# A change to a kernel

A Trainium2 kernel in raw Bass. Each change is traced through the code before it is run; then its result is given, and at the end why.

## The inputs

From the reference program:

~~~python
kernel_name = 'mk_flamingo_gated_d1_seqx_r2_16b317'
~~~

The reference program's inputs, by name, type and shape:

~~~text
x: float32 [16, 256, 1024]
ctx_1024: float32 [16, 256, 512]
mask_Bx1x2048_ff1: float32 [16, 1, 1024]
mask_Bx1x1024_ff1: float32 [16, 1, 512]
g_xattn: float32 [1]
g_ffn: float32 [1]
L0_xattn_wq: float32 [256, 256]
L0_xattn_bq: float32 [256]
L0_xattn_wk: float32 [256, 256]
L0_xattn_bk: float32 [256]
L0_xattn_wv: float32 [256, 256]
L0_xattn_bv: float32 [256]
L0_xattn_wo: float32 [256, 256]
L0_xattn_bo: float32 [256]
L0_xattn_gamma: float32 [256]
L0_xattn_beta: float32 [256]
L0_ffn_w1: float32 [1024, 1024]
L0_ffn_w3: float32 [1024, 1024]
L0_ffn_w2: float32 [1024, 1024]
L0_ffn_wr: float32 [8, 1024]
~~~

## The kernel

This version passes the check below. Parts that the changes do not touch are left out, as marked.

~~~python
from contextlib import ExitStack
import concourse.bass as bass
from concourse import mybir
ALU = mybir.AluOpType
ACT = mybir.ActivationFunctionType
AX = mybir.AxisListType
F32 = mybir.dt.float32
F16 = mybir.dt.float16
BF16 = mybir.dt.bfloat16
I32 = mybir.dt.int32
U32 = mybir.dt.uint32
RMAX = bass.bass_isa.ReduceOp.max
P = 128
NB = 16
S = 256
T = 1024
TC = 512
HD = 32
NE = 8
CH = S // P
TT = T // P
CT = TC // P
PAIRS = NB // 2
TOK = 2 * S
FT = T // P
KT = TOK // P
GROUPS = FT + 2 * KT
STAGES = 15
EPS = 1e-5
SCORE = 1.0 / float(S // 8 ** 0.5)
XS = 1024.0
WS = 1024.0
TS = 64.0
MS = 8.0
SMALL = 16 * 15
W1_TR = range(3, 7)
ROUTER_FIRST = (7, 8, 9)
ROUTER = (6, 7, 8)
H1S = 2.0 ** -16
H2S = 2.0 ** -16
def build(nc, a, out):
    ctx = ExitStack()
    def sb(name, shape, dt=F32):
        return ctx.enter_context(nc.sbuf_tensor(name, shape, dt))
    def sem(name):
        return ctx.enter_context(nc.semaphore(name))
    def need(eng, s, count):
        if isinstance(count, int) and count <= 0:
            return
        eng.wait_ge(s, count)
# ... lines 51 to 54 left out
    def first_pair(j):
        return isinstance(j, int) and j == 0
    def token_stages(j):
        return (12, 14) if first_pair(j) else (13, 14)
    with ctx:
# ... lines 60 to 68 left out
        h1_lo = sb("h1_lo", [P, FT, TOK], F16)
# ... lines 70 to 85 left out
        bv_b = act_t[:, 1, S:2 * S].rearrange("p (c n) -> p c n", c=CH)
# ... lines 87 to 96 left out
        wqk_hi = sb("wqk_hi", [P, CH, 2 * S], F16)
        wqk_lo = sb("wqk_lo", [P, CH, 2 * S], F16)
# ... lines 99 to 101 left out
        bv_hi = sb("bv_hi", [P, CH, P], F16)
        bv_lo = sb("bv_lo", [P, CH, P], F16)
        wr_t = sb("wr_t", [P, FT, 2 * NE], F16)
        acc = sb("acc", [P, FT, 2 * NE])
        ident = sb("ident", [P, P])
# ... lines 107 to 118 left out
        mvc = sb("mvc", [P, 8, 2])
        co = sb("co", [P, 4, 2])
        co2 = sb("co2", [P, 4, 2])
        coc = sb("coc", [P, 5, 8])
# ... lines 123 to 125 left out
        tg = sb("tg", [P, 2])
        wsum = sb("wsum", [P, 2, FT])
        sc = sb("sc", [P, 4, 4])
        ms = sb("ms", [P, 2, 4])
# ... lines 130 to 142 left out
        gts = sb("gts", [P, KT, 2 * NE], F16)
        acs = qkb_b[:, 0:FT * NE].rearrange("p (f n) -> p f n", f=FT)
        wrs = x_hi[0:NE, 0].rearrange("p c t -> p (c t)").bitcast(F32)
        out8 = x_lo[0:NE, 0].rearrange("p c t -> p (c t)").bitcast(F32)
        bank = [ctx.enter_context(nc.psum_tensor(f"bank{n}", [P, 512], F32)) for n in range(8)]
        att = bank[0:4]
        fbk = bank[4:6]
        rbk, abk = bank[6], bank[7]
        wbk = bank[4:8]
        x_in = [sem(f"x_in{b}") for b in range(2)]
        out_done = [sem(f"out_done{b}") for b in range(2)]
        y_in = [sem(f"y_in{b}") for b in range(2)]
        names = """mrow_in w1a_in w1b_in w3a_in w3b_in small_in
            ident_set s_zero sc_zero w_rows w_max w_all w_clamp w_bits w_scale w_tr w_hi w_lo wr_tr wr_hi wr_lo
            ws_stat ws_mv ws_var ws_rstd ws_coef ws_norm ws_tr ws_copy ws_lo
            mask_tr mask_copy mask_sq tg_set gcol_set bias_set fs_part fs_set
# ... lines 159 to 168 left out
        sm = {n: sem(n) for n in names}
# ... lines 170 to 172 left out
        wn = ub[:, 0, :].rearrange("p (w n) -> p w n", w=8)
        ws = ub[:, 1, :].rearrange("p (w n) -> p w n", w=8)
        msk = act_t[:, 0, 0:P]
        mskc = act_t[0:NB * CT, 0, P:2 * P]
        vrow = act_t[0:6, 0, 2 * P:3 * P]
        vcol = act_t[:, 1, 0:6]
        graw = act_t[:, 1, 8:10]
        smalls = [(wn[:, 2 * n:2 * n + 2, :], a[w].rearrange("(c p) n -> p c n", p=P))
                  for n, w in enumerate(("wq", "wk", "wv", "wo"))]
        smalls += [(wrs, a["wr"]), (msk, a["mask"].rearrange("q o (t p) -> (q o t) p", p=P)),
                   (mskc, a["mask_cond"].rearrange("q o (t p) -> (q o t) p", p=P)),
                   (qkb_b[:, 0:S], a["bq"].partition_broadcast(P)), (qkb_b[:, S:2 * S], a["bk"].partition_broadcast(P)),
                   (bo_b[:, :], a["bo"].partition_broadcast(P)),
# ... lines 186 to 193 left out
        def _(sp):
            def load_x(j):
                for b in range(2):
                    need(sp, out_done[b], 16 * j)
                    need(sp, sm["xs2_ready"], 2 * j + b - 1)
                    sp.dma_start(xa[b], xd[2 * j + b]).then_inc(x_in[b], 16)
            def load_y(j, b):
                need(sp, sm["e_mm"], TT * (2 * j + b - 1))
                sp.dma_start(ya[b], yd[2 * j + b]).then_inc(y_in[b], 16)
            def load_mask(q):
                need(sp, sm["xpre_ready"], q)
                sp.dma_start(mrow[:, :], a["mask"][q, 0, :].partition_broadcast(P)).then_inc(sm["mrow_in"], 16)
            def store(j):
                for b in range(2):
                    q = 2 * j + b
                    need(sp, sm["x2_ready"], 4 * q + 4)
                    sp.dma_start(od[q], xa[b]).then_inc(out_done[b], 16)
            def pair(j, last=False):
                load_x(j)
                load_mask(2 * j + 1)
                if not last:
                    load_y(j + 1, 0)
                    load_mask(2 * j + 2)
                    load_y(j + 1, 1)
                store(j)
            load_x(0)
            for dst, src in smalls[8:]:
                sp.dma_start(dst, src).then_inc(sm["small_in"], 16)
            for b in range(2):
                sp.dma_start(ya[b], yd[b]).then_inc(y_in[b], 16)
            load_mask(0)
            sp.wait_ge(sm["small_in"], SMALL)
            for w, dst in (("w1", w1n), ("w3", w3n)):
                for k in range(FT):
# ... lines 228 to 246 left out
        def _(pool):
# ... lines 248 to 260 left out
            def coefs(q, mvt, cot, n, eps, scale, what, used, mask=None):
                s_mv, s_var, s_rstd, s_coef = (sm[what + x] for x in ("_mv", "_var", "_rstd", "_coef"))
                pool.wait_ge(s_mv, q + 1)
                if used is not None:
                    need(pool, *used)
                pool.tensor_tensor(cot[:, 1, 0:n], mvt[:, 0:n, 0], minus[:, 0:n], ALU.mult)
                pool.tensor_scalar(cot[:, 0, 0:n], mvt[:, 0:n, 1], eps, scale ** -2, ALU.add, ALU.mult)\
                    .then_inc(s_var, 1)
                pool.wait_ge(s_var, q + 1)
                if mask is None:
                    pool.tensor_tensor(cot[:, 2, 0:n], cot[:, 0, 0:n], nhalf[:, 0:n], ALU.pow).then_inc(s_rstd, 1)
                else:
                    pool.tensor_tensor(cot[:, 4, 0:n], cot[:, 0, 0:n], nhalf[:, 0:n], ALU.pow)\
                        .then_inc(sm["cn_mask"], 1)
                    pool.wait_ge(sm["cn_mask"], q + 1)
                    pool.tensor_tensor(cot[:, 2, 0:n], cot[:, 4, 0:n], mask, ALU.mult).then_inc(s_rstd, 1)
                pool.wait_ge(s_rstd, q + 1)
                pool.tensor_tensor(cot[:, 3, 0:n], cot[:, 1, 0:n], cot[:, 2, 0:n], ALU.mult).then_inc(s_coef, 1)
            def largest(n, k):
                pool.wait_ge(sm["w_max"], n + 1)
                pool.partition_all_reduce(sc[:, k, 1:2], sc[:, k, 0:1], P, RMAX).then_inc(sm["w_all"], 1)
            def y_largest(j, n):
                pool.wait_ge(sm["y_max"], 2 * j + 2)
                pool.tensor_tensor(pspare[:, :], minus[:, 0:1], minus[:, 0:1], ALU.mult)
                pool.partition_all_reduce(ms[:, 1, 0:n], ms[:, 0, 0:n], P, RMAX).then_inc(sm["y_all"], 1)
            def ln1(q):
                coefs(q, mv, co, CH, EPS, XS, "ln1", (sm["xs_ready"], q))
            def x_low(q, b):
                pool.wait_ge(sm["xhi_ready"], q + 1)
                pool.tensor_tensor(x_lo[:, b], xs[b], x_hi[:, b], ALU.subtract).then_inc(sm["xlo_ready"], 1)
            def add_beta(q, b, c):
                for n in (2 * c, 2 * c + 1):
                    h = slice(TC * (n % 2), TC * (n % 2) + TC)
                    if n == 0:
                        pool.wait_ge(sm["mrow_in"], 16 * (q + 1))
                        pool.wait_ge(sm["xs_ready"], q + 1)
                        pool.wait_ge(sm["gcol_set"], 1)
                        need(pool, sm["xpre_ready"], q)
# ... lines 299 to 303 left out
                    pool.tensor_tensor(xa[b][:, c, h], xa[b][:, c, h], mtmp[:, :], ALU.add)\
                        .then_inc(sm["mtmp_step" if n < 3 else "xpre_ready"], 1)
            def attention(j, s, jn=None):
                if s == 1 and first_pair(j):
                    largest(1, 0)
                if s == 12 and jn is not None:
                    y_largest(jn, 2)
                if s in (3, 4) and not first_pair(j):
                    ln1(2 * j + s - 3)
                if s in (2, 3):
                    b = s - 2
                    pool.wait_ge(sm["sm_copy"], 2 * j + b + 1)
                    pool.tensor_tensor(u[b], bo_b[:, :].unsqueeze(1).broadcast_to([P, TT, S]),
                                       m1c[:, b, :].unsqueeze(2).broadcast_to([P, TT, S]), ALU.mult)\
                        .then_inc(sm["ub_part"], 1)
                if s in (5, 6):
                    x_low(2 * j + s - 5, s - 5)
                if s in (1, 2) and first_pair(j):
                    add_beta(s - 1, s - 1, 0)
                    add_beta(s - 1, s - 1, 1)
                if s in (7, 8):
                    b, q = s - 7, 2 * j + s - 7
                    if s == 7 and not first_pair(j):
                        add_beta(q, b, 0)
                    coefs(q, mvc, coc, TT, EPS * XS * XS, 1.0, "cn", (sm["v_ready"], TT * q), m1c[:, b, :])
                    if s == 8 and not first_pair(j):
                        add_beta(q, b, 0)
                    if not first_pair(j):
                        add_beta(q, b, 1)
                if s in (10, 11):
                    b, q = s - 10, 2 * j + s - 10
                    coefs(q, mv2, co2, CH, EPS, XS, "ln2", (sm["xs2_ready"], q))
            ln1(0)
            ln1(1)
            coefs(0, mvc, coc, 8, EPS, 1.0, "ws", None)
            pool.wait_ge(sm["w_max"], 1)
            y_largest(0, 4)
            for s in range(STAGES):
                attention(0, s, 1)
            largest(2, 1)
            with pool.Fori(0, PAIRS - 2) as i:
                for s in range(STAGES):
                    attention(i + 1, s, i + 2)
# ... lines 347 to 349 left out
        def _(pe):
            def prepare():
                pe.wait_ge(sm["ident_set"], 1)
                pe.wait_ge(sm["small_in"], SMALL)
                pe.transpose(fbk[0][:, 0:P], msk, ident[:, :])
                pe.transpose(fbk[0][:, P:P + NB * CT], mskc, ident[0:NB * CT, 0:NB * CT])
                pe.transpose(fbk[0][:, 2 * P:2 * P + 6], vrow, ident[0:6, 0:6]).then_inc(sm["mask_tr"], 1)
                for d in range(FT):
                    last = pe.transpose(fbk[1][:, NE * d:NE * d + NE], wrs[:, P * d:P * d + P], ident[0:NE, 0:NE])
                last.then_inc(sm["wr_tr"], 1)
                pe.wait_ge(sm["ws_norm"], 8)
                for n in range(3):
                    for r in range(4):
                        w, o, c = (r // 2, r % 2, n) if n < 2 else (3, r % 2, r // 2)
                        last = pe.transpose(att[n][:, P * r:P * r + P], ws[:, 2 * w + o, P * c:P * c + P], ident[:, :])
                    last.then_inc(sm["ws_tr"], 1)
                pe.wait_ge(sm["ws_copy"], 3)
                pe.wait_ge(sm["ws_lo"], 2)
                pe.wait_ge(sm["wv_lo_set"], 1)
                pe.wait_ge(sm["bv_lo_set"], 1)
            def weight(i):
                src, n = (w1n, w3n)[i // 16], i % 16
                if i == 0:
                    pe.wait_ge(sm["mask_copy"], 1)
                    pe.wait_ge(sm["wr_lo"], 1)
                if n == 0:
                    for half in "ab":
                        pe.wait_ge(sm[f"w{1 + 2 * (i // 16)}{half}_in"], 64)
                need(pe, sm["w_lo"], i - 3 if i < 16 else i - 1)
                bk = wbk[i % 4] if i < 16 else wbk[2 + i % 2]
                for r in range(4):
                    last = pe.transpose(bk[:, P * r:P * r + P], src[:, n // 2, 4 * (n % 2) + r, :], ident[:, :])
                last.then_inc(sm["w_tr"], 1)
            def project(q, b, t):
                if t == 0:
# ... lines 385 to 408 left out
                    mm = pe.matmul(att[3][:, S * g:S * g + S], sblk[:, b, g, :], wo_t[:, g, :], start=True, stop=True)
                mm.then_inc(sm["t1_mm"], 1)
            def times_value(q, b):
                pe.wait_ge(sm["t1_evac"], q + 1)
                need(pe, *((sm["sm_copy"], q + 2) if b == 0 else (sm["mt_lo"], q)))
                parts = ((wv_hi, t1_hi), (wv_hi, t1_lo), (wv_lo, t1_hi))
                for c in range(CH):
# ... lines 416 to 464 left out
            def attention(j, s, d):
                b = s % 2
                if s == 0 and d in (4, 5, 6, 7):
                    project(2 * j, 0, (4, 5, 6, 7).index(d))
                elif s == 2 and d in (3, 4, 6, 7):
                    project(2 * j + 1, 1, (3, 4, 6, 7).index(d))
                elif s in (1, 3) and d == 2:
                    scores(2 * j + s // 2, s // 2)
                elif s in (3, 4) and d == 4:
                    out_times_scores(2 * j + s - 3, s - 3)
                elif (s, d) in ((4, 0), (5, 2)):
                    times_value(2 * j + s - 4, s - 4)
                elif s in (7, 8):
                    b = s - 7
                    long_product(2 * j + b, b, d)
                elif s in (10, 11) and d % 2 == 0:
                    attention_back(2 * j + b, b, d // 2)
                elif s in token_stages(j) and d % 2 == 0:
                    b = token_stages(j).index(s)
                    tokens_transposed(2 * j + b, b, d // 2)
# ... lines 485 to 561 left out
            for s in range(STAGES):
                if s in W1_TR:
                    for i in range(4):
                        weight(4 * (s - W1_TR[0]) + i)
                for d in range(FT):
                    attention(0, s, d)
            pe.wait_ge(sm["w_lo"], 16)
# ... lines 569 to 587 left out
        def _(act):
            def normed(q, b, c_, s_coef, s_done):
                act.wait_ge(s_coef, q + 1)
                for c in range(CH):
                    ins = act.activation(xs[b][:, c, :], xa[b][:, c, :], ACT.Identity,
                                         bias=c_[:, 3, c:c + 1], scale=c_[:, 2, c:c + 1])
                ins.then_inc(s_done, 1)
            for dst, src in smalls[:8]:
                act.dma_start(dst, src).then_inc(sm["small_in"], 16)
            for b in range(2):
                normed(b, b, co, sm["ln1_coef"], sm["xs_ready"])
            act.wait_ge(sm["small_in"], SMALL)
            act.activation(tg[:, :], graw, ACT.Tanh).then_inc(sm["tg_set"], 1)
            act.wait_ge(sm["ws_coef"], 1)
            for n in range(8):
                act.activation(ws[:, n, :], wn[:, n, :], ACT.Identity, bias=coc[:, 3, n:n + 1], scale=coc[:, 2, n:n + 1])\
                    .then_inc(sm["ws_norm"], 1)
            for n in range(3):
                act.wait_ge(sm["ws_tr"], n + 1)
                if n < 2:
                    act.activation(wqk_hi[:, n, :], att[n][:, :], ACT.Copy, scale=WS).then_inc(sm["ws_copy"], 1)
                else:
                    act.activation(wo_t[:, :, :], att[n][:, :].rearrange("p (c n) -> p c n", c=CH), ACT.Copy)\
                        .then_inc(sm["ws_copy"], 1)
            act.wait_ge(sm["ws_norm"], 8)
            act.activation(wv_hi[:, :, :], ws[:, 4:6, :], ACT.Copy, scale=WS).then_inc(sm["wv_hi_set"], 1)
            act.wait_ge(sm["w_scale"], 1)
            act.wait_ge(sm["bias_set"], 1)
            act.activation(bv_hi[:, :, :], bv_b[:, :, :], ACT.Copy, scale=sc[:, 3, 2:3]).then_inc(sm["bv_hi_set"], 1)
            act.wait_ge(sm["wr_tr"], 1)
            act.activation(wr_t[:, :, 0:NE], fbk[1][:, 0:FT * NE].rearrange("p (d n) -> p d n", d=FT), ACT.Copy,
                           scale=sc[:, 2, 2:3]).then_inc(sm["wr_hi"], 1)
            def weight(i):
                dst, n, k = (w1_hi, w3_hi)[i // 16], i % 16, i // 16
                if n == 0:
                    act.wait_ge(sm["w_scale"], 2 + k)
                act.wait_ge(sm["w_tr"], 2 * (i // 2) + 2)
                bk = wbk[i % 4] if i < 16 else wbk[2 + i % 2]
                act.activation(dst[:, n // 2, 512 * (n % 2):512 * (n % 2) + 512], bk[:, :], ACT.Copy,
                               scale=sc[:, k, 2:3]).then_inc(sm["w_hi"], 1)
            def y_high(j, b):
                act.wait_ge(sm["y_scale"], j + 1)
                act.activation(y_hi[b], ya[b], ACT.Copy, scale=ysc[:, 1, b:b + 1]).then_inc(sm["y_hi_set"], 1)
            def attention(j, s):
                if s in (0, 2):
                    b, q = s // 2, 2 * j + s // 2
                    for t in range(CT):
                        act.wait_ge(sm["qk_evac"], CT * q + t + 1)
                        act.activation(qk[b][:, t, 0:S], qk[b][:, t, 0:S], ACT.Copy, scale=mcc[:, b, t:t + 1])\
                            .then_inc(sm["q_ready"], 1)
                if s in (1, 3):
                    q = 2 * j + s // 2
                    act.wait_ge(sm["sm_sub"], q + 1)
                    act.activation(dg[:, :, :], dg[:, :, :], ACT.Exp, scale=SCORE).then_inc(sm["sm_exp"], 1)
                if s in (4, 5):
                    b, q = s - 4, 2 * j + s - 4
                    act.wait_ge(sm["mt_mm"], q + 1)
                    act.activation(m_hi[:, b], att[2][:, :].rearrange("p (c n) -> p c n", c=CH), ACT.Copy,
                                   scale=MS / (WS * TS))\
                        .then_inc(sm["mt_hi"], 1)
                    act.wait_ge(sm["cb_mm"], q + 1)
                    act.activation(cb[:, b, :], att[3][:, 0:S], ACT.Copy, scale=fs[:, 4:5]).then_inc(sm["cb_evac"], 1)
                if s in (3, 4):
                    q = 2 * j + s - 3
                    act.wait_ge(sm["t1_mm"], q + 1)
                    act.activation(t1_hi[:, :, :], att[3][:, :].rearrange("p (c n) -> p c n", c=CH), ACT.Copy,
                                   scale=TS).then_inc(sm["t1_high"], 1)
                if s in (8, 9):
                    b, q = s - 8, 2 * j + s - 8
                    act.wait_ge(sm["cn_coef"], q + 1)
                    for t in range(TT):
                        act.activation(u[b][:, t, :], u[b][:, t, :], ACT.Identity, bias=coc[:, 3, t:t + 1],
                                       scale=coc[:, 2, t:t + 1]).then_inc(sm["v_ready"], 1)
                if s in token_stages(j):
                    b = token_stages(j).index(s)
                    q = 2 * j + b
                    for n in range(4):
                        act.wait_ge(sm["g_mm"], 4 * q + n + 1)
                        act.activation(xt_hi[:, 2 * n:2 * n + 2, S * b:S * b + S],
                                       att[n][:, :].rearrange("p (t n) -> p t n", t=2), ACT.Copy)\
                            .then_inc(sm["xt_hi_set"], 1)
                if s in (11, 12):
                    normed(2 * j + s - 11, s - 11, co2, sm["ln2_coef"], sm["xs2_ready"])
            def attention_late(j, s, jn=None):
                if s in (13, 14) and jn is not None:
                    y_high(jn, s - 13)
                if s in (4, 5) and not first_pair(j):
                    normed(2 * j + s - 4, s - 4, co, sm["ln1_coef"], sm["xs_ready"])
# ... lines 676 to 685 left out
            def gates(j):
                act.wait_ge(sm["rt_gap"], j + 1)
                act.activation(gd[:, 1, :], gd[:, 0, :], ACT.Exp, scale=fs[:, 2:3]).then_inc(sm["rt_exp"], 1)
# ... lines 689 to 701 left out
                    attention_late(ja, g - 1, jn)
                if g == (ROUTER_FIRST if w3 else ROUTER)[1]:
                    gates(j)
            def row_sums(k):
                for half in "ab":
                    act.wait_ge(sm[f"w{1 + 2 * k}{half}_in"], 64)
                for f in range(FT):
                    spoil = ((xt_hi, xt_lo), (h1_hi, h1_lo))[k][f // 4][:, 2 * (f % 4):2 * (f % 4) + 2, :]
                    spoil = spoil.rearrange("p a n -> p (a n)").rearrange("p (k c) -> p k c", k=FT)
                    act.activation(spoil.bitcast(BF16), (w1n, w3n)[k][:, :, f, :], ACT.Abs,
                                   accum_out=wsum[:, k, f:f + 1]).then_inc(sm["w_rows"], 1)
            for b in range(2):
                y_high(0, b)
            row_sums(0)
            for s in range(STAGES):
                if s in W1_TR:
                    for i in range(4):
                        weight(4 * (s - W1_TR[0]) + i)
                attention(0, s)
                attention_late(0, s, 1)
                if s in (4, 6):
                    b = (s - 4) // 2
                    act.wait_ge(sm["qk_mm"], CT * (b + 1))
                    act.activation(x_hi[:, b], xs[b], ACT.Copy).then_inc(sm["xhi_ready"], 1)
                if s == 6:
                    row_sums(1)
            act.wait_ge(sm["fs_set"], 1)
            for g in range(GROUPS):
                group(0, g, 1, w3=True, jn=2)
# ... lines 731 to 743 left out
        def _(dve):
            def carry():
                dve.memset(spare[:, :], 0.0)
            def y_largest(j, b):
                dve.wait_ge(y_in[b], 16 * (j + 1))
                dve.tensor_reduce(ms[:, 0, b:b + 1], ya[b], AX.XY, ALU.max, apply_absolute_value=True)\
                    .then_inc(sm["y_max"], 1)
            def y_scale(j):
                dve.wait_ge(sm["y_all"], j + 1)
                dve.tensor_scalar(ysc[:, 0, :], ms[:, 1, 0:2], 1e-30, None, ALU.max).then_inc(sm["y_clamp"], 1)
                dve.wait_ge(sm["y_clamp"], j + 1)
                si = ysc[:, :, :].bitcast(I32)
                dve.tensor_scalar(si[:, 0, :], si[:, 0, :], 0x7F800000, None, ALU.bitwise_and)\
                    .then_inc(sm["y_bits"], 1)
                dve.wait_ge(sm["y_bits"], j + 1)
                dve.tensor_scalar(si[:, 1, :], si[:, 0, :], -1.0, float(268 << 23), ALU.mult, ALU.add)
                dve.tensor_scalar(si[:, 2, :], si[:, 0, :], -float(24 << 23), None, ALU.add).then_inc(sm["y_scale"], 1)
            def y_low(j, b):
                dve.wait_ge(sm["y_hi_set"], 2 * j + b + 1)
                dve.scalar_tensor_tensor(out=y_lo[b], in0=ya[b], scalar=ysc[:, 1, b:b + 1], in1=y_hi[b],
                                         op0=ALU.mult, op1=ALU.subtract).then_inc(sm["y_split"], 1)
            def powers(n, ks, src):
                dve.tensor_scalar(sc[:, ks, 0], src, 1e-30, None, ALU.max).then_inc(sm["w_clamp"], 1)
                dve.wait_ge(sm["w_clamp"], n + 1)
                si = sc[:, ks, :].bitcast(I32)
                dve.tensor_scalar(si[:, :, 0], si[:, :, 0], 0x7F800000, None, ALU.bitwise_and)\
                    .then_inc(sm["w_bits"], 1)
                dve.wait_ge(sm["w_bits"], n + 1)
                dve.tensor_scalar(si[:, :, 2], si[:, :, 0], -1.0, float(268 << 23), ALU.mult, ALU.add)
                dve.tensor_scalar(si[:, :, 3], si[:, :, 0], -float(14 << 23), None, ALU.add)\
                    .then_inc(sm["w_scale"], 1)
                dve.wait_ge(sm["w_scale"], n + 1)
            def scale_of(n, k):
                dve.tensor_reduce(sc[:, k, 0:1], wsum[:, k, :], AX.X, ALU.max,
                                  apply_absolute_value=True).then_inc(sm["w_max"], 1)
                dve.wait_ge(sm["w_all"], n)
                powers(n, slice(k, k + 1), sc[:, k, 1:2])
            def prepare():
                dve.wait_ge(sm["small_in"], SMALL)
                for n in range(8):
                    ins = dve.bn_stats(bst2[:, n, :], wn[:, n, :])
                ins.then_inc(sm["ws_stat"], 1)
                dve.wait_ge(sm["ws_stat"], 1)
                for n in range(8):
                    ins = dve.bn_aggr(mvc[:, n, :], bst2[:, n, :])
                ins.then_inc(sm["ws_mv"], 1)
                dve.wait_ge(sm["mask_tr"], 1)
                dve.tensor_copy(vcol, fbk[0][:, 2 * P:2 * P + 6])
                dve.tensor_copy(mtab[:, :, 0:16], fbk[0][:, 0:P].rearrange("p (j n) -> p j n", j=PAIRS))
                dve.tensor_copy(mtab[:, :, 48:56], fbk[0][:, P:P + 64].rearrange("p (j n) -> p j n", j=PAIRS))\
                    .then_inc(sm["mask_copy"], 1)
                dve.wait_ge(sm["mask_copy"], 1)
                dve.tensor_tensor(mtab[:, :, 16:32], mtab[:, :, 0:16], mtab[:, :, 0:16], ALU.mult)
                dve.tensor_tensor(mtab[:, :, 48:56], mtab[:, :, 48:56], mtab[:, :, 48:56], ALU.mult)\
                    .then_inc(sm["mask_sq"], 1)
                dve.wait_ge(sm["mask_sq"], 1)
                dve.tensor_scalar(mtab[:, :, 32:48], mtab[:, :, 16:32], 1.0 / MS, None, ALU.mult)\
                    .then_inc(sm["mask_sq"], 1)
                dve.wait_ge(sm["mask_sq"], 2)
                dve.wait_ge(sm["tg_set"], 1)
                dve.tensor_scalar(gcol[:, :, :], vcol[:, 2:6].rearrange("p (a c) -> p a c", a=2),
                                  tg[:, 0:1], None, ALU.mult).then_inc(sm["gcol_set"], 1)
                dve.tensor_scalar(bo_b[:, :], bo_b[:, :], XS, None, ALU.mult)
                dve.wait_ge(sm["s_zero"], 1)
                for g in range(CH):
                    ins = dve.tensor_scalar(bv_b[:, g, :], bv_b[:, g, :], vcol[:, g:g + 1], None, ALU.mult)
                ins.then_inc(sm["bias_set"], 1)
                dve.wait_ge(sm["bias_set"], 1)
                dve.wait_ge(sm["sc_zero"], 1)
                dve.tensor_reduce(ms[0:NE, 0, 2:3], wrs, AX.X, ALU.max, apply_absolute_value=True)
                dve.tensor_reduce(ms[:, 0, 3:4], vcol[:, 0:CH], AX.X, ALU.max, apply_absolute_value=True)\
                    .then_inc(sm["w_max"], 1)
                for b in range(2):
                    y_largest(0, b)
                for n in range(2):
                    dve.wait_ge(sm["ws_copy"], n + 1)
                    dve.scalar_tensor_tensor(out=wqk_lo[:, n, :], in0=att[n][:, :], scalar=WS, in1=wqk_hi[:, n, :],
                                             op0=ALU.mult, op1=ALU.subtract).then_inc(sm["ws_lo"], 1)
                dve.wait_ge(sm["wv_hi_set"], 1)
                dve.scalar_tensor_tensor(out=wv_lo[:, :, :], in0=ws[:, 4:6, :], scalar=WS, in1=wv_hi[:, :, :],
                                         op0=ALU.mult, op1=ALU.subtract).then_inc(sm["wv_lo_set"], 1)
                y_scale(0)
                powers(0, slice(2, 4), ms[:, 1, 2:4])
                dve.tensor_scalar(fs[:, 4:5], sc[:, 3, 3:4], XS / TS, None, ALU.mult).then_inc(sm["cb_scale"], 1)
                dve.wait_ge(sm["bv_hi_set"], 1)
                dve.scalar_tensor_tensor(out=bv_lo[:, :, :], in0=bv_b[:, :, :], scalar=sc[:, 3, 2:3], in1=bv_hi[:, :, :],
                                         op0=ALU.mult, op1=ALU.subtract).then_inc(sm["bv_lo_set"], 1)
                dve.wait_ge(sm["wr_hi"], 1)
                dve.scalar_tensor_tensor(out=wr_t[:, :, NE:2 * NE],
                                         in0=fbk[1][:, 0:FT * NE].rearrange("p (d n) -> p d n", d=FT),
                                         scalar=sc[:, 2, 2:3], in1=wr_t[:, :, 0:NE], op0=ALU.mult, op1=ALU.subtract)\
                    .then_inc(sm["wr_lo"], 1)
            def weight_scale(k):
                dve.wait_ge(sm["w_rows"], FT * (k + 1))
                scale_of(1 + k, k)
                scales(k)
            def weight(i):
                (hi, lo), n, k = ((w1_hi, w1_lo), (w3_hi, w3_lo))[i // 16], i % 16, i // 16
                at = slice(512 * (n % 2), 512 * (n % 2) + 512)
                bk = wbk[i % 4] if i < 16 else wbk[2 + i % 2]
                dve.wait_ge(sm["w_hi"], i + 1)
                dve.scalar_tensor_tensor(out=lo[:, n // 2, at], in0=bk[:, :], scalar=sc[:, k, 2:3],
                                         in1=hi[:, n // 2, at], op0=ALU.mult, op1=ALU.subtract)\
                    .then_inc(sm["w_lo"], 1)
            def scales(k):
                if k == 0:
                    dve.tensor_scalar(fs[:, 0:1], sc[:, 0, 3:4], 0.5 / XS, None, ALU.mult)
                    dve.tensor_scalar(fs[:, 2:3], sc[:, 2, 3:4], 1.0 / XS, None, ALU.mult).then_inc(sm["fs_set"], 1)
                else:
                    dve.tensor_scalar(fs[:, 1:2], sc[:, 0, 3:4], sc[:, 1, 3:4], 1 / (4 * XS * H1S), ALU.mult, ALU.mult)\
                        .then_inc(sm["fs_part"], 1)
                    dve.wait_ge(sm["fs_part"], 1)
                    dve.tensor_scalar(fs[:, 3:4], fs[:, 1:2], tg[:, 1:2], 1 / H2S, ALU.mult, ALU.mult)\
                        .then_inc(sm["fs_set"], 1)
            def ln1(j, b):
                q = 2 * j + b
                dve.wait_ge(x_in[b], 16 * (j + 1))
                need(dve, sm[("ln2_mv", "ln1_mv")[b]], q)
                for n in range(4):
                    ins = dve.bn_stats(bst[:, n, :], xa[b][:, n // 2, TC * (n % 2):TC * (n % 2) + TC])
                ins.then_inc(sm["ln1_stat"], 1)
                dve.wait_ge(sm["ln1_stat"], q + 1)
                need(dve, sm["ln1_coef"], q)
                carry()
                for c in range(CH):
                    ins = dve.bn_aggr(mv[:, c, :], bst[:, 2 * c:2 * c + 2, :])
                ins.then_inc(sm["ln1_mv"], 1)
# ... lines 871 to 947 left out
            def masks(j):
                need(dve, sm["cn_coef"], 2 * j)
                need(dve, sm["q_ready"], 2 * CT * j)
                dve.tensor_copy(mcur[:, :], mtab[:, j, :]).then_inc(sm["mcur_set"], 1)
                dve.wait_ge(sm["mcur_set"], j + 1)
            def attention(j, s):
                if s in (0, 2):
                    b, q = s // 2, 2 * j + s // 2
                    for t in range(CT):
                        dve.wait_ge(sm["qk_mm"], CT * q + t + 1)
                        dve.scalar_tensor_tensor(out=qk[b][:, t, :], in0=att[t][:, :], scalar=ysc[:, 2, b:b + 1],
                                                 in1=qkb_b[:, :], op0=ALU.mult, op1=ALU.add).then_inc(sm["qk_evac"], 1)
                if s in (1, 3):
                    softmax(2 * j + s // 2, s // 2)
                if s == 4:
                    m_low(2 * j, 0)
                if s in (3, 4):
                    q = 2 * j + s - 3
                    dve.wait_ge(sm["t1_high"], q + 1)
                    dve.scalar_tensor_tensor(out=t1_lo[:, :, :], in0=att[3][:, :].rearrange("p (c n) -> p c n", c=CH),
                                             scalar=TS, in1=t1_hi[:, :, :], op0=ALU.mult, op1=ALU.subtract)\
                        .then_inc(sm["t1_evac"], 1)
                if s in (3, 4) and not first_pair(j):
                    ln1(j, s - 3)
                if s in (5, 6):
                    bias_tiles(2 * j + s - 5, s - 5)
                if s in (5, 6) and not first_pair(j):
                    x_high(2 * j + s - 5, s - 5)
                if s == 5:
                    m_low(2 * j + 1, 1)
                if s in (7, 8):
                    attention_out(2 * j + s - 7, s - 7)
                if s in (10, 11):
                    residual(2 * j + s - 10, s - 10)
                if s in token_stages(j):
                    b = token_stages(j).index(s)
                    q = 2 * j + b
                    for n in range(4):
                        dve.wait_ge(sm["xt_hi_set"], 4 * q + n + 1)
                        dve.tensor_tensor(xt_lo[:, 2 * n:2 * n + 2, S * b:S * b + S],
                                          att[n][:, :].rearrange("p (t n) -> p t n", t=2),
                                          xt_hi[:, 2 * n:2 * n + 2, S * b:S * b + S], ALU.subtract)\
                            .then_inc(sm["xt_lo_set"], 1)
            def y_next(j, s):
                if s in (10, 11):
                    y_largest(j, s - 10)
                if s == 13:
                    y_scale(j)
                if s == 14:
                    for b in range(2):
                        y_low(j, b)
# ... lines 999 to 1083 left out
                dve.wait_ge(sm["acc_ready"], PAIRS + 1 + h)
                dve.tensor_tensor(acs[:, blocks, :], acc[:, blocks, 0:NE], acc[:, blocks, NE:2 * NE], ALU.add)\
                    .then_inc(sm["acs_set"], 1)
            ln1(0, 0)
            ln1(0, 1)
            prepare()
            for b in range(2):
                y_low(0, b)
            masks(0)
            for s in range(STAGES):
                if s in W1_TR:
                    for i in range(4):
                        weight(4 * (s - W1_TR[0]) + i)
                attention(0, s)
                y_next(1, s)
                if s == 0:
                    weight_scale(0)
                if s == 12:
                    weight_scale(1)
            for g in range(GROUPS):
                group(0, g, 1, w3=True, jn=2)
# ... lines 1105 to 1121 left out
_INS = {"x": "x", "ctx": "ctx_1024", "mask": "mask_Bx1x2048_ff1", "mask_cond": "mask_Bx1x1024_ff1",
# ... lines 1123 to 1127 left out
def kernel(**inputs):
# ... lines 1129 to 1134 left out
    for short, name in _INS.items():
        v = _np.ascontiguousarray(inputs[name])
        arrays[f"in_{short}_dram"] = v
        aps[short] = nc.dram_tensor(f"in_{short}_dram", v.shape, _mybir.dt.from_np(v.dtype), kind="ExternalInput").ap()
    out = nc.dram_tensor("out_0_dram", (NB, S, T), _mybir.dt.from_np(_np.dtype("float32")), kind="ExternalOutput").ap()
# ... lines 1140 to 1143 left out
~~~

## The check

Each version is built for the chip and then run in the instruction-level simulator with its race detector on. The run must end, and the outputs must be finite and agree with the reference within bounds. A version can fail by a data race, a semaphore race, a deadlock, NaN or inf, wrong values, a read of memory that it has not written, or a refusal by the build. The simulator fills memory that was never written with NaN and refuses most reads of bytes that still belong to an earlier tile.

## Change 1, to the kernel above

~~~diff
--- before.py
+++ after.py
@@ -32,8 +32,8 @@
 WS = 1024.0
 TS = 64.0
 MS = 8.0
-SMALL = 16 * 15
-W1_TR = range(3, 7)
+SMALL = 16 * 11
+W1_TR = (4, 5, 6, 9)
 ROUTER_FIRST = (7, 8, 9)
 ROUTER = (6, 7, 8)
 H1S = 2.0 ** -16
@@ -152,7 +152,7 @@
         x_in = [sem(f"x_in{b}") for b in range(2)]
         out_done = [sem(f"out_done{b}") for b in range(2)]
         y_in = [sem(f"y_in{b}") for b in range(2)]
-        names = """mrow_in w1a_in w1b_in w3a_in w3b_in small_in
+        names = """wn_in mrow_in w1a_in w1b_in w3a_in w3b_in small_in
             ident_set s_zero sc_zero w_rows w_max w_all w_clamp w_bits w_scale w_tr w_hi w_lo wr_tr wr_hi wr_lo
             ws_stat ws_mv ws_var ws_rstd ws_coef ws_norm ws_tr ws_copy ws_lo
             mask_tr mask_copy mask_sq tg_set gcol_set bias_set fs_part fs_set
@@ -177,9 +177,9 @@
         vrow = act_t[0:6, 0, 2 * P:3 * P]
         vcol = act_t[:, 1, 0:6]
         graw = act_t[:, 1, 8:10]
-        smalls = [(wn[:, 2 * n:2 * n + 2, :], a[w].rearrange("(c p) n -> p c n", p=P))
-                  for n, w in enumerate(("wq", "wk", "wv", "wo"))]
-        smalls += [(wrs, a["wr"]), (msk, a["mask"].rearrange("q o (t p) -> (q o t) p", p=P)),
+        mats = [(wn[:, 2 * n:2 * n + 2, :], a[w].rearrange("(c p) n -> p c n", p=P))
+                for n, w in enumerate(("wq", "wk", "wv", "wo"))]
+        smalls = [(wrs, a["wr"]), (msk, a["mask"].rearrange("q o (t p) -> (q o t) p", p=P)),
                    (mskc, a["mask_cond"].rearrange("q o (t p) -> (q o t) p", p=P)),
                    (qkb_b[:, 0:S], a["bq"].partition_broadcast(P)), (qkb_b[:, S:2 * S], a["bk"].partition_broadcast(P)),
                    (bo_b[:, :], a["bo"].partition_broadcast(P)),
@@ -216,11 +216,11 @@
                     load_mask(2 * j + 2)
                     load_y(j + 1, 1)
                 store(j)
-            load_x(0)
-            for dst, src in smalls[8:]:
-                sp.dma_start(dst, src).then_inc(sm["small_in"], 16)
             for b in range(2):
                 sp.dma_start(ya[b], yd[b]).then_inc(y_in[b], 16)
+            load_x(0)
+            for dst, src in smalls[4:]:
+                sp.dma_start(dst, src).then_inc(sm["small_in"], 16)
             load_mask(0)
             sp.wait_ge(sm["small_in"], SMALL)
             for w, dst in (("w1", w1n), ("w3", w3n)):
@@ -279,10 +279,13 @@
             def largest(n, k):
                 pool.wait_ge(sm["w_max"], n + 1)
                 pool.partition_all_reduce(sc[:, k, 1:2], sc[:, k, 0:1], P, RMAX).then_inc(sm["w_all"], 1)
-            def y_largest(j, n):
+            def y_largest(j):
                 pool.wait_ge(sm["y_max"], 2 * j + 2)
                 pool.tensor_tensor(pspare[:, :], minus[:, 0:1], minus[:, 0:1], ALU.mult)
-                pool.partition_all_reduce(ms[:, 1, 0:n], ms[:, 0, 0:n], P, RMAX).then_inc(sm["y_all"], 1)
+                pool.partition_all_reduce(ms[:, 1, 0:2], ms[:, 0, 0:2], P, RMAX).then_inc(sm["y_all"], 1)
+            def small_largest():
+                pool.wait_ge(sm["w_max"], 1)
+                pool.partition_all_reduce(ms[:, 1, 2:4], ms[:, 0, 2:4], P, RMAX).then_inc(sm["w_all"], 1)
             def ln1(q):
                 coefs(q, mv, co, CH, EPS, XS, "ln1", (sm["xs_ready"], q))
             def x_low(q, b):
@@ -304,10 +307,14 @@
                     pool.tensor_tensor(xa[b][:, c, h], xa[b][:, c, h], mtmp[:, :], ALU.add)\
                         .then_inc(sm["mtmp_step" if n < 3 else "xpre_ready"], 1)
             def attention(j, s, jn=None):
-                if s == 1 and first_pair(j):
+                if s == 0 and first_pair(j):
+                    small_largest()
+                if s == 3 and first_pair(j):
                     largest(1, 0)
+                if s == 9 and first_pair(j):
+                    largest(2, 1)
                 if s == 12 and jn is not None:
-                    y_largest(jn, 2)
+                    y_largest(jn)
                 if s in (3, 4) and not first_pair(j):
                     ln1(2 * j + s - 3)
                 if s in (2, 3):
@@ -333,14 +340,12 @@
                 if s in (10, 11):
                     b, q = s - 10, 2 * j + s - 10
                     coefs(q, mv2, co2, CH, EPS, XS, "ln2", (sm["xs2_ready"], q))
+            coefs(0, mvc, coc, 8, EPS, 1.0, "ws", None)
+            y_largest(0)
             ln1(0)
             ln1(1)
-            coefs(0, mvc, coc, 8, EPS, 1.0, "ws", None)
-            pool.wait_ge(sm["w_max"], 1)
-            y_largest(0, 4)
             for s in range(STAGES):
                 attention(0, s, 1)
-            largest(2, 1)
             with pool.Fori(0, PAIRS - 2) as i:
                 for s in range(STAGES):
                     attention(i + 1, s, i + 2)
@@ -350,6 +355,12 @@
         def _(pe):
             def prepare():
                 pe.wait_ge(sm["ident_set"], 1)
+                pe.wait_ge(sm["ws_norm"], 8)
+                for n in range(3):
+                    for r in range(4):
+                        w, o, c = (r // 2, r % 2, n) if n < 2 else (3, r % 2, r // 2)
+                        last = pe.transpose(att[n][:, P * r:P * r + P], ws[:, 2 * w + o, P * c:P * c + P], ident[:, :])
+                    last.then_inc(sm["ws_tr"], 1)
                 pe.wait_ge(sm["small_in"], SMALL)
                 pe.transpose(fbk[0][:, 0:P], msk, ident[:, :])
                 pe.transpose(fbk[0][:, P:P + NB * CT], mskc, ident[0:NB * CT, 0:NB * CT])
@@ -357,16 +368,8 @@
                 for d in range(FT):
                     last = pe.transpose(fbk[1][:, NE * d:NE * d + NE], wrs[:, P * d:P * d + P], ident[0:NE, 0:NE])
                 last.then_inc(sm["wr_tr"], 1)
-                pe.wait_ge(sm["ws_norm"], 8)
-                for n in range(3):
-                    for r in range(4):
-                        w, o, c = (r // 2, r % 2, n) if n < 2 else (3, r % 2, r // 2)
-                        last = pe.transpose(att[n][:, P * r:P * r + P], ws[:, 2 * w + o, P * c:P * c + P], ident[:, :])
-                    last.then_inc(sm["ws_tr"], 1)
                 pe.wait_ge(sm["ws_copy"], 3)
                 pe.wait_ge(sm["ws_lo"], 2)
-                pe.wait_ge(sm["wv_lo_set"], 1)
-                pe.wait_ge(sm["bv_lo_set"], 1)
             def weight(i):
                 src, n = (w1n, w3n)[i // 16], i % 16
                 if i == 0:
@@ -409,6 +412,9 @@
                     mm = pe.matmul(att[3][:, S * g:S * g + S], sblk[:, b, g, :], wo_t[:, g, :], start=True, stop=True)
                 mm.then_inc(sm["t1_mm"], 1)
             def times_value(q, b):
+                if first_pair(q):
+                    pe.wait_ge(sm["wv_lo_set"], 1)
+                    pe.wait_ge(sm["bv_lo_set"], 1)
                 pe.wait_ge(sm["t1_evac"], q + 1)
                 need(pe, *((sm["sm_copy"], q + 2) if b == 0 else (sm["mt_lo"], q)))
                 parts = ((wv_hi, t1_hi), (wv_hi, t1_lo), (wv_lo, t1_hi))
@@ -562,7 +568,7 @@
             for s in range(STAGES):
                 if s in W1_TR:
                     for i in range(4):
-                        weight(4 * (s - W1_TR[0]) + i)
+                        weight(4 * W1_TR.index(s) + i)
                 for d in range(FT):
                     attention(0, s, d)
             pe.wait_ge(sm["w_lo"], 16)
@@ -592,12 +598,10 @@
                     ins = act.activation(xs[b][:, c, :], xa[b][:, c, :], ACT.Identity,
                                          bias=c_[:, 3, c:c + 1], scale=c_[:, 2, c:c + 1])
                 ins.then_inc(s_done, 1)
-            for dst, src in smalls[:8]:
+            for dst, src in mats:
+                act.dma_start(dst, src).then_inc(sm["wn_in"], 16)
+            for dst, src in smalls[:4]:
                 act.dma_start(dst, src).then_inc(sm["small_in"], 16)
-            for b in range(2):
-                normed(b, b, co, sm["ln1_coef"], sm["xs_ready"])
-            act.wait_ge(sm["small_in"], SMALL)
-            act.activation(tg[:, :], graw, ACT.Tanh).then_inc(sm["tg_set"], 1)
             act.wait_ge(sm["ws_coef"], 1)
             for n in range(8):
                 act.activation(ws[:, n, :], wn[:, n, :], ACT.Identity, bias=coc[:, 3, n:n + 1], scale=coc[:, 2, n:n + 1])\
@@ -611,12 +615,6 @@
                         .then_inc(sm["ws_copy"], 1)
             act.wait_ge(sm["ws_norm"], 8)
             act.activation(wv_hi[:, :, :], ws[:, 4:6, :], ACT.Copy, scale=WS).then_inc(sm["wv_hi_set"], 1)
-            act.wait_ge(sm["w_scale"], 1)
-            act.wait_ge(sm["bias_set"], 1)
-            act.activation(bv_hi[:, :, :], bv_b[:, :, :], ACT.Copy, scale=sc[:, 3, 2:3]).then_inc(sm["bv_hi_set"], 1)
-            act.wait_ge(sm["wr_tr"], 1)
-            act.activation(wr_t[:, :, 0:NE], fbk[1][:, 0:FT * NE].rearrange("p (d n) -> p d n", d=FT), ACT.Copy,
-                           scale=sc[:, 2, 2:3]).then_inc(sm["wr_hi"], 1)
             def weight(i):
                 dst, n, k = (w1_hi, w3_hi)[i // 16], i % 16, i // 16
                 if n == 0:
@@ -702,29 +700,46 @@
                     attention_late(ja, g - 1, jn)
                 if g == (ROUTER_FIRST if w3 else ROUTER)[1]:
                     gates(j)
-            def row_sums(k):
+            def small_high():
+                act.wait_ge(sm["w_scale"], 1)
+                act.wait_ge(sm["bias_set"], 1)
+                act.activation(bv_hi[:, :, :], bv_b[:, :, :], ACT.Copy, scale=sc[:, 3, 2:3]).then_inc(sm["bv_hi_set"], 1)
+                act.wait_ge(sm["wr_tr"], 1)
+                act.activation(wr_t[:, :, 0:NE], fbk[1][:, 0:FT * NE].rearrange("p (d n) -> p d n", d=FT), ACT.Copy,
+                               scale=sc[:, 2, 2:3]).then_inc(sm["wr_hi"], 1)
+            def row_sums(k, fs_):
                 for half in "ab":
                     act.wait_ge(sm[f"w{1 + 2 * k}{half}_in"], 64)
-                for f in range(FT):
+                for f in fs_:
                     spoil = ((xt_hi, xt_lo), (h1_hi, h1_lo))[k][f // 4][:, 2 * (f % 4):2 * (f % 4) + 2, :]
                     spoil = spoil.rearrange("p a n -> p (a n)").rearrange("p (k c) -> p k c", k=FT)
                     act.activation(spoil.bitcast(BF16), (w1n, w3n)[k][:, :, f, :], ACT.Abs,
                                    accum_out=wsum[:, k, f:f + 1]).then_inc(sm["w_rows"], 1)
             for b in range(2):
                 y_high(0, b)
-            row_sums(0)
+            act.wait_ge(sm["small_in"], SMALL)
+            act.activation(tg[:, :], graw, ACT.Tanh).then_inc(sm["tg_set"], 1)
+            for b in range(2):
+                normed(b, b, co, sm["ln1_coef"], sm["xs_ready"])
             for s in range(STAGES):
                 if s in W1_TR:
                     for i in range(4):
-                        weight(4 * (s - W1_TR[0]) + i)
+                        weight(4 * W1_TR.index(s) + i)
                 attention(0, s)
                 attention_late(0, s, 1)
                 if s in (4, 6):
                     b = (s - 4) // 2
                     act.wait_ge(sm["qk_mm"], CT * (b + 1))
                     act.activation(x_hi[:, b], xs[b], ACT.Copy).then_inc(sm["xhi_ready"], 1)
+                if s == 0:
+                    row_sums(0, range(0, 2))
+                if s == 1:
+                    small_high()
+                    row_sums(0, range(2, 5))
+                if s == 2:
+                    row_sums(0, range(5, FT))
                 if s == 6:
-                    row_sums(1)
+                    row_sums(1, range(FT))
             act.wait_ge(sm["fs_set"], 1)
             for g in range(GROUPS):
                 group(0, g, 1, w3=True, jn=2)
@@ -773,20 +788,22 @@
                 dve.tensor_scalar(si[:, :, 3], si[:, :, 0], -float(14 << 23), None, ALU.add)\
                     .then_inc(sm["w_scale"], 1)
                 dve.wait_ge(sm["w_scale"], n + 1)
-            def scale_of(n, k):
-                dve.tensor_reduce(sc[:, k, 0:1], wsum[:, k, :], AX.X, ALU.max,
-                                  apply_absolute_value=True).then_inc(sm["w_max"], 1)
-                dve.wait_ge(sm["w_all"], n)
-                powers(n, slice(k, k + 1), sc[:, k, 1:2])
-            def prepare():
-                dve.wait_ge(sm["small_in"], SMALL)
+            def weights_ready():
+                dve.wait_ge(sm["wn_in"], 64)
                 for n in range(8):
                     ins = dve.bn_stats(bst2[:, n, :], wn[:, n, :])
                 ins.then_inc(sm["ws_stat"], 1)
                 dve.wait_ge(sm["ws_stat"], 1)
+                carry()
                 for n in range(8):
                     ins = dve.bn_aggr(mvc[:, n, :], bst2[:, n, :])
                 ins.then_inc(sm["ws_mv"], 1)
+            def qk_low():
+                for n in range(2):
+                    dve.wait_ge(sm["ws_copy"], n + 1)
+                    dve.scalar_tensor_tensor(out=wqk_lo[:, n, :], in0=att[n][:, :], scalar=WS, in1=wqk_hi[:, n, :],
+                                             op0=ALU.mult, op1=ALU.subtract).then_inc(sm["ws_lo"], 1)
+            def mask_tables():
                 dve.wait_ge(sm["mask_tr"], 1)
                 dve.tensor_copy(vcol, fbk[0][:, 2 * P:2 * P + 6])
                 dve.tensor_copy(mtab[:, :, 0:16], fbk[0][:, 0:P].rearrange("p (j n) -> p j n", j=PAIRS))
@@ -800,6 +817,7 @@
                 dve.tensor_scalar(mtab[:, :, 32:48], mtab[:, :, 16:32], 1.0 / MS, None, ALU.mult)\
                     .then_inc(sm["mask_sq"], 1)
                 dve.wait_ge(sm["mask_sq"], 2)
+            def biases():
                 dve.wait_ge(sm["tg_set"], 1)
                 dve.tensor_scalar(gcol[:, :, :], vcol[:, 2:6].rearrange("p (a c) -> p a c", a=2),
                                   tg[:, 0:1], None, ALU.mult).then_inc(sm["gcol_set"], 1)
@@ -808,21 +826,15 @@
                 for g in range(CH):
                     ins = dve.tensor_scalar(bv_b[:, g, :], bv_b[:, g, :], vcol[:, g:g + 1], None, ALU.mult)
                 ins.then_inc(sm["bias_set"], 1)
-                dve.wait_ge(sm["bias_set"], 1)
                 dve.wait_ge(sm["sc_zero"], 1)
                 dve.tensor_reduce(ms[0:NE, 0, 2:3], wrs, AX.X, ALU.max, apply_absolute_value=True)
                 dve.tensor_reduce(ms[:, 0, 3:4], vcol[:, 0:CH], AX.X, ALU.max, apply_absolute_value=True)\
                     .then_inc(sm["w_max"], 1)
-                for b in range(2):
-                    y_largest(0, b)
-                for n in range(2):
-                    dve.wait_ge(sm["ws_copy"], n + 1)
-                    dve.scalar_tensor_tensor(out=wqk_lo[:, n, :], in0=att[n][:, :], scalar=WS, in1=wqk_hi[:, n, :],
-                                             op0=ALU.mult, op1=ALU.subtract).then_inc(sm["ws_lo"], 1)
                 dve.wait_ge(sm["wv_hi_set"], 1)
                 dve.scalar_tensor_tensor(out=wv_lo[:, :, :], in0=ws[:, 4:6, :], scalar=WS, in1=wv_hi[:, :, :],
                                          op0=ALU.mult, op1=ALU.subtract).then_inc(sm["wv_lo_set"], 1)
-                y_scale(0)
+            def small_low():
+                dve.wait_ge(sm["w_all"], 1)
                 powers(0, slice(2, 4), ms[:, 1, 2:4])
                 dve.tensor_scalar(fs[:, 4:5], sc[:, 3, 3:4], XS / TS, None, ALU.mult).then_inc(sm["cb_scale"], 1)
                 dve.wait_ge(sm["bv_hi_set"], 1)
@@ -833,9 +845,13 @@
                                          in0=fbk[1][:, 0:FT * NE].rearrange("p (d n) -> p d n", d=FT),
                                          scalar=sc[:, 2, 2:3], in1=wr_t[:, :, 0:NE], op0=ALU.mult, op1=ALU.subtract)\
                     .then_inc(sm["wr_lo"], 1)
+            def row_largest(k):
+                dve.wait_ge(sm["w_rows"], FT * (k + 1))
+                dve.tensor_reduce(sc[:, k, 0:1], wsum[:, k, :], AX.X, ALU.max,
+                                  apply_absolute_value=True).then_inc(sm["w_max"], 1)
             def weight_scale(k):
-                dve.wait_ge(sm["w_rows"], FT * (k + 1))
-                scale_of(1 + k, k)
+                dve.wait_ge(sm["w_all"], k + 2)
+                powers(k + 1, slice(k, k + 1), sc[:, k, 1:2])
                 scales(k)
             def weight(i):
                 (hi, lo), n, k = ((w1_hi, w1_lo), (w3_hi, w3_lo))[i // 16], i % 16, i // 16
@@ -1084,20 +1100,32 @@
                 dve.wait_ge(sm["acc_ready"], PAIRS + 1 + h)
                 dve.tensor_tensor(acs[:, blocks, :], acc[:, blocks, 0:NE], acc[:, blocks, NE:2 * NE], ALU.add)\
                     .then_inc(sm["acs_set"], 1)
+            weights_ready()
+            for b in range(2):
+                y_largest(0, b)
             ln1(0, 0)
             ln1(0, 1)
-            prepare()
+            qk_low()
+            y_scale(0)
+            mask_tables()
             for b in range(2):
                 y_low(0, b)
             masks(0)
+            biases()
             for s in range(STAGES):
                 if s in W1_TR:
                     for i in range(4):
-                        weight(4 * (s - W1_TR[0]) + i)
+                        weight(4 * W1_TR.index(s) + i)
                 attention(0, s)
                 y_next(1, s)
-                if s == 0:
+                if s == 1:
+                    small_low()
+                if s == 2:
+                    row_largest(0)
+                if s == 3:
                     weight_scale(0)
+                if s == 8:
+                    row_largest(1)
                 if s == 12:
                     weight_scale(1)
             for g in range(GROUPS):
~~~

### Trace

1. The diff, hunk by hunk.
- Constants: `SMALL` 240 → 176; `W1_TR` (3,4,5,6) → (4,5,6,9).
- Names: new semaphore `wn_in`.
- `smalls`: the four matrices become `mats`; 11 small loads remain.
- SP: `ya` loads go first; `smalls[4:]` replaces `smalls[8:]`.
- Pool: `y_largest` reduces `ms` columns 0:2; new `small_largest` takes columns 2:4; `largest` moves to stages 3 and 9; `coefs` "ws" and `y_largest` precede `ln1`.
- PE: weight transposes (att[0..2]) precede mask and router transposes (fbk); two waits move to `times_value`.
- ACT: matrices load on `wn_in`; `normed` and Tanh go later; `small_high` and split `row_sums` run inside stages.
- DVE: `prepare` is split; `scale_of` becomes `row_largest` plus `weight_scale`; a `carry()` is added.

2. Load counts. ACT issues `mats` (4 × 16 = 64 on `wn_in`) and `smalls[:4]`; SP issues `smalls[4:]`, 7 loads. 11 × 16 = 176 equals `SMALL`, and `wait_ge(sm["wn_in"], 64)` is the full count. The Trainium skill's DMA page says only the full increment means all data landed. Both waits are full.

3. Does DVE read small loads without `small_in`? Its direct wait is gone. `mask_tables` waits `mask_tr`, which PE raises after `small_in`. `biases` waits `tg_set`, raised by ACT after `small_in`. `qkb_b`, `bo_b`, `bv_b` and `wrs` are all read later than these. Ordered transitively.

4. Startup cycle? DVE: `weights_ready` (DMA only), `y_largest` twice, `ln1(0,0)`, `ln1(0,1)`, `qk_low`, `y_scale(0)`. Pool: "ws" coefficients, `y_largest(0)` at `y_max` 2, `ln1(0)`, `ln1(1)`. DVE `ln1(0,1)` needs `ln1_coef` ≥ 1, given by Pool `ln1(0)`. Pool `ln1(1)` needs `xs_ready` ≥ 1, given by ACT `normed(0)`, which is now behind `y_high`. `y_high` needs `y_scale` 1 from DVE, after `qk_low`, which needs `ws_copy` 2. `ws_copy` comes from ACT after PE `ws_tr`, and needs only `ws_coef` and `ident_set`. Nothing in that chain needs Pool `ln1(1)`. No cycle.

5. `w_max`, `w_all`, `w_scale`. `biases` raises `w_max` to 1; `row_largest(0)` to 2; `row_largest(1)` to 3. Pool: `small_largest` waits 1, `largest(1,0)` waits 2, `largest(2,1)` waits 3; `w_all` becomes 1, 2, 3. DVE waits `w_all` 1 in `small_low`, 2 and 3 in `weight_scale` (`k + 2`). `powers(0)`, `powers(1)`, `powers(2)` wait `w_clamp` 1, 2, 3. ACT `weight` waits `w_scale` 2 or 3. One producer each; counts agree.

6. Stages 1 to 3. ACT at s=1 raises `sm_exp`, then `small_high` waits `w_scale` 1. DVE finishes `softmax`, then `small_low` raises it after `w_all` 1; Pool gave that at s=0. DVE then waits `bv_hi_set`, which ACT gives directly. At s=2 ACT brings `w_rows` to 2+3+3 = 8; DVE `row_largest(0)` raises `w_max` 2; Pool at s=3 reduces; DVE ends s=3 with `weight_scale(0)`. Pool's earlier `add_beta` needs `gcol_set`, raised before DVE stage 0. No printed wait closes a cycle; the bodies of `softmax` and `scores` are partly left out.

7. PE waits moved to `times_value`. `first_pair(q)` is true only for integer 0, the first call, at s=4. PE order covers later calls. `bv_lo_set` comes from DVE s=1 and `fs[:, 4:5]` is written before it, so ACT's `cb` copy, behind `cb_mm`, is ordered too.

8. PSUM. att[0] and att[1] are read by ACT, then by DVE after `ws_copy`; PE passes `ws_lo` 2 and `ws_copy` 3 before `project`. fbk[1] is read by ACT then DVE at s=1; PE `weight(0)`, now at s=4, waits `mask_copy` and `wr_lo`. The PSUM page's bank-collision rule is satisfied on these paths. Could stage 9's transposes, on banks 4 to 7, meet attention's banks? Printed attention code uses `att`, banks 0 to 3; `long_product` and `attention_back` are left out.

9. `weight` at s=9. The index runs 0..3, 4..7, 8..11, then 12..15. PE `weight(12)` needs `w_lo` 9, available after s=6. ACT `weight(12)` waits `w_tr` 14; PE `weight(13)` needs `w_lo` 10. Fine. `weight(15)` needs 12, the count reached at s=6. PE's later `w_lo` 16 is met after DVE's s=9. Whether `w1n` shares bytes with something used at stages 7 and 8 is not printed.

10. Stages 8 and 12. ACT `row_sums(1)` at s=6 brings `w_rows` to 16; DVE s=8 raises `w_max` 3; Pool s=9 gives `w_all` 3; DVE waits for it at s=12. Pool's s=8 "cn" coefficients need `v_ready` 8 from ACT s=8, which waits only Pool s=7. No cycle.

11. Overlaid buffers. `wrs` lies in `x_hi[0:NE, 0]`, overwritten by ACT at s=4. PE's reads end before `wr_tr`, awaited in `small_high`. DVE's reduction is before `w_max` 1 → `w_all` 1 → `w_scale` 1, also awaited. Next, `ws` is read by `wv_lo` in `biases`; Pool overwrites `ub` only after `sm_copy`, downstream of DVE's softmax. `bv_b` now lives until DVE s=1; in the old code its use also ran past `gcol_set`, so an overlay with `add_beta`'s temporary on those bytes would have raced already. `row_sums` still precedes the `xt` writes at stages 12 and 14: `xt_hi` by ACT behind its wait for `w_scale` 2, `xt_lo` by DVE behind `xt_hi_set`.

12. Same-engine hazards. Removing DVE's `bias_set` wait leaves a reduction of `wrs` and `vcol`, neither written by the `bv_b` scaling; `vcol` is covered by `mask_copy`. `bv_lo` reads `bv_b` after `bv_hi_set`, and ACT waited `bias_set` first. `y_low` reads `ysc` after `y_hi_set`, which followed `y_scale`. `bn_aggr` still follows the `ws_stat` wait, and `carry()` writes only `spare`.

13. `ms` and zeroing. `y_largest(0, b)` writes `ms[:, 0, 0:2]` and used to come after `dve.wait_ge(sm["sc_zero"], 1)`; that wait is now later, in `biases`. Is there a clear by another engine that DVE could now meet? No printed DVE, ACT or PE line does the clearing, so it belongs to unprinted setup, and its extent is not shown. The printed need for zeros is column 2 beyond partition `NE`, since `ms[0:NE, 0, 2:3]` is a partial write read by an all-partition maximum. That column is still written after the `sc_zero` wait. If the clear spans columns 0:2, the moved reduction is unordered with it, as nothing from Pool reaches DVE before `y_largest`. This remains open on an unseen line.

14. Weighing. Counts, startup order, stage order and the printed overlays all close. The riskiest new access is the early `ms[:, 0, 0:2]` write; the zero-dependent column stays guarded by `sc_zero` in `biases`, but a wider clear would make a data race. No fault is established by the printed lines, so the forecast is a pass with that reservation.

Verdict before the run: it passes the check (chance of passing: 60 in 100).

### Result

The version failed with a data race.

~~~text
RaceCondition: Single-core race (core 0)
WRITE(ms) without proper synchronization with prior op WRITE(ms) which is Pool instruction #9, but this WRITE is only synchronized with Pool instructions through #4.
Prior Instruction I-200 :  PL Memset out=[dt.float32@ms_set:[[8, 128], [1, 8]]] mode=Const constant=0  update:S[sc_zero]++1
Current Instruction I-4581 : DVE TensorReduce wait:S[y_in0]>=16 out=[dt.float32@ms_set:[[8, 128], [1, 1]]] in=[dt.float32@x_lo_set:[[2048, 128], [512, 2], [1, 512]]] op=AluOpType.max axis=AxisListType.XY apply_absolute_value=True  update:S[y_max]++1
~~~

## Trying a fix

Step 13 of the trace found this fault and left it open. Prior I-200, Pool instruction #9, clears all eight columns of `ms` and raises `sc_zero`. Current I-4581 is `y_largest(0, 0)` on DVE, covered only through Pool #4. A repair can supply `sc_zero` before that first reduction; waiting once before the loop serves both batches.

~~~diff
--- before.py
+++ after.py
@@ -1102,4 +1102,5 @@
                     .then_inc(sm["acs_set"], 1)
             weights_ready()
+            dve.wait_ge(sm["sc_zero"], 1)
             for b in range(2):
                 y_largest(0, b)
~~~

The clear itself raises `sc_zero`, so waiting for 1 orders both early writes of `ms` behind it. The semaphore is only read once more, so no count changes. The clear likely sits in Pool's setup ahead of its first wait on DVE, which leaves no cycle. The remaining risk is a second race hidden by this one, since `y_high` and the `ysc` writes also moved ahead and their overlays are not printed. Chance of passing: 77 in 100.

The patched version failed with a data race.

~~~text
RaceCondition: Single-core race (core 0)
WRITE(x_hi) without proper synchronization with prior op READ(x_hi) which is PE instruction #16, but this WRITE is only synchronized with PE instructions through #12.
Prior Instruction I-602 :  PE Matmult out=[dt.float32@bank5_set:[[512, 128], [1, 8]]] in=[dt.float32@ident_set:[[128, 8], [1, 8]], dt.float32@x_hi_set:[[2048, 8], [1, 128]]] start_tensor_calc=True stop_tensor_calc=True is_transpose=True tile_size=(32, 128) tile_position=(0, 0) 
Current Instruction I-3728 : ACT Activation wait:S[y_scale]>=1 out=[dt.float16@x_hi_set:[[4096, 128], [1, 1024]]] in=[dt.float32@x_lo_set:[[2048, 128], [1, 1024]], 0, dt.float32@ysc_set+2:[[6, 128], [1, 1]], 0] func=ActivationFunctionType.Copy  update:S[y_hi_set]++1
~~~

### A second try, on top of the first

The run shows the `ms` fault gone and a second one that it hid. I-602, PE instruction #16, is a router transpose reading `wrs`, which lies in `x_hi[0:NE, 0]`. I-3728 is ACT's `y_high(0, 0)`, whose output lies on the same `x_hi` bytes and which knows PE only through #12. The change moved those transposes behind the weight transposes and moved the `wr_tr` wait into `small_high`, after `y_high`. DVE's maximum of `wrs` has the same slip: it sits in `biases`, after `y_low`, which waits for `y_hi_set`, so it would reduce overwritten bytes. ACT must wait for both readers. Waiting for `w_max` would deadlock, so the reduction moves into `mask_tables`, behind `mask_tr`, where `mask_copy` covers it; ACT then waits for `wr_tr` and `mask_copy`.

~~~diff
--- before.py
+++ after.py
@@ -716,4 +716,6 @@
                     act.activation(spoil.bitcast(BF16), (w1n, w3n)[k][:, :, f, :], ACT.Abs,
                                    accum_out=wsum[:, k, f:f + 1]).then_inc(sm["w_rows"], 1)
+            act.wait_ge(sm["wr_tr"], 1)
+            act.wait_ge(sm["mask_copy"], 1)
             for b in range(2):
                 y_high(0, b)
@@ -806,4 +808,5 @@
             def mask_tables():
                 dve.wait_ge(sm["mask_tr"], 1)
+                dve.tensor_reduce(ms[0:NE, 0, 2:3], wrs, AX.X, ALU.max, apply_absolute_value=True)
                 dve.tensor_copy(vcol, fbk[0][:, 2 * P:2 * P + 6])
                 dve.tensor_copy(mtab[:, :, 0:16], fbk[0][:, 0:P].rearrange("p (j n) -> p j n", j=PAIRS))
@@ -828,5 +831,4 @@
                 ins.then_inc(sm["bias_set"], 1)
                 dve.wait_ge(sm["sc_zero"], 1)
-                dve.tensor_reduce(ms[0:NE, 0, 2:3], wrs, AX.X, ALU.max, apply_absolute_value=True)
                 dve.tensor_reduce(ms[:, 0, 3:4], vcol[:, 0:CH], AX.X, ALU.max, apply_absolute_value=True)\
                     .then_inc(sm["w_max"], 1)
~~~

Both readers of `wrs` now finish before `y_high`, and `y_low` follows through `y_hi_set`. No cycle arises: PE reaches `wr_tr` from `ws_norm` and `small_in`, and DVE reaches `mask_copy` without `y_hi_set`. The reduction keeps its orders, `sc_zero` before the loop and `small_in` through `mask_tr`; no count changes. What remains is a third overlay, most likely of `act_t`, whose `bv_b` now lives into stage 1, or a slip in a left-out line. Chance of passing: 73 in 100.

The patched version passed the check.

The run confirms the two `ACT` waits and the moved reduction together, not the move alone; the patched version was not run on a chip. The patch cures the fault. It gives up part of the early y path: `y_high` now waits for the small loads, through `mask_tr` and `wr_tr`, and for the mask copies. The `sc_zero` wait in `biases` and the `wr_tr` wait in `small_high` remain, now redundant.

## Why change 1 failed

In the kernel before the change, `prepare` waited for `sc_zero` before its first write to `ms`, and queue order carried that protection to `y_largest(0, b)`. The rule is the detector's, shown in its message: two engines' writes to the same bytes need an order between them. The increment sits on the clear itself, so the wait is a cure.

A chip is exposed too: the Trainium skill's architecture page says engines run independently and meet only through semaphores. A late memset would zero the maximum, and the scale would then come from the `1e-30` clamp (not run). The load wait makes that unlikely in time, but it does not forbid it.

The second fault has the mirrored rule: a buffer may be overwritten only after its last reader on every other engine. Before the change, ACT's queue held the waits for `w_scale` 1 and `wr_tr` ahead of `y_high`. The first followed DVE's reduction through `w_max` and Pool, and the second followed PE's transposes.

The trace in hindsight. Step 13 reached the right pair, then left it as "This remains open on an unseen line", and step 14 forecast a pass. The clear might have covered only column 2, the step allowed.

The printed code pointed the other way. `ms` is `[P, 2, 4]`, the old order put every DVE write to `ms` behind `dve.wait_ge(sm["sc_zero"], 1)`, and the change moved two of those writes ahead of it. A lost guard on the same buffer deserved more weight than a hope about the extent.

Its remark that "nothing from Pool reaches DVE before `y_largest`" is too strong: the first message says ordering reaches Pool instruction #4.

Step 11 missed the second fault. It names stage 4 as the overwrite of `wrs` and counts the waits in `small_high` as enough, but never asks about `y_high(0, b)`, which the change put ahead of them. Where `y_hi` lies is not printed; the second message shows it in `x_hi`. A waiting order that a move disturbs had to be compared with the old one even where the overlay was out of sight.

Step 11 also argues falsely that an overlay of `bv_b` with `add_beta`'s temporary "would have raced already". In the old code Pool ran `largest(1, 0)` at stage 1 ahead of `add_beta`, and its wait for `w_max` 2 was met only after DVE had finished `prepare`, `bv_lo` included. The change moves `largest(1, 0)` to stage 3, so the printed lines no longer give that order. Where `mtmp` lies is not printed; the patched version ran without a race there. Step 14's statement that the printed overlays all close rests on these two arguments of step 11, so it does not hold either.

To carry over. When a split routine moves a write ahead of a wait it used to follow, list every buffer that wait guarded by queue order, and every earlier reader as well as writer of the bytes written. A zeroing of the whole small tile by another engine must be ordered before the moved write, even if that column never needs the zero.
